# A change to a kernel

A Trainium2 kernel in Tile for eight cores. Each change is traced through the code before it is run; then its result is given, and at the end why.

## The inputs

From the reference program:

~~~python
kernel_name = 'mk_xattn_seq_d2_seqx_r4_68b0c5'
~~~

The reference program's inputs, by name, type and shape, before any split over the cores:

~~~text
x: bfloat16 [32, 128, 1024]
ctx_4096: bfloat16 [32, 128, 1024]
L0_xattn_wq_rgb: bfloat16 [128, 128]
L0_xattn_wk_rgb: bfloat16 [128, 128]
L0_xattn_wv_rgb: bfloat16 [128, 128]
L0_xattn_wq_point: bfloat16 [128, 128]
L0_xattn_wk_point: bfloat16 [128, 128]
L0_xattn_wv_point: bfloat16 [128, 128]
L0_xattn_proj_r2p: bfloat16 [128, 128]
L0_xattn_proj_p2r: bfloat16 [128, 128]
L1_xattn_Wq: bfloat16 [128, 128]
L1_xattn_bq: bfloat16 [128]
L1_xattn_Wk: bfloat16 [128, 128]
L1_xattn_bk: bfloat16 [128]
L1_xattn_Wv: bfloat16 [128, 128]
L1_xattn_bv: bfloat16 [128]
L1_xattn_Wo: bfloat16 [128, 128]
L1_xattn_bo: bfloat16 [128]
L1_xattn_gn_w: bfloat16 [128]
L1_xattn_gn_b: bfloat16 [128]
~~~

## The kernel

This version passes the check below.

~~~python
import concourse.bass as bass
import concourse.tile as tile
from concourse import mybir
from concourse.libnrt import PhysicalAddress, get_dma_mask_from_physical, logical_to_physical_core_id
BF = mybir.dt.bfloat16
F32 = mybir.dt.float32
AF = mybir.ActivationFunctionType
ALU = mybir.AluOpType
AX = mybir.AxisListType
GROUP = [list(range(8))]
POOL, SP = mybir.EngineType.Pool, mybir.EngineType.SP
PE, DVE, ACT = mybir.EngineType.PE, mybir.EngineType.DVE, mybir.EngineType.Activation
NB, C, L, D = 4, 128, 1024, 16
NEG = -1.0e30
EPS = 1e-5
TRACE = (0, 1, 2, 3)
EARLY = (0,)
PREFILL = ()
SCHEDULE = """
f@512 f@512 f@512 f@512 f@512 0.ya 0.yb 0.yae@V 0.ybe@V 0.xa bq@V 0.GYa 0.xae@V W1 0.GYb hi@V W1e@A 0.xb lo@V
1.M12 0.GXa mh@V 0.xbe@A 0.gye@V 0.M12 W2 0.sbke@V 0.VV 0.M1 0.GXb W2e@A 0.vse@V 0.M2 0.gxe@V 0.S3 1.yt 0.r3@V
0.UU 0.e3@A 0.GXX 1.yte@V 0.ue@A 1.xt 0.gxxe@A 0.c3@V 0.S12 0.n3@A W3 1.xte@V 1.GY W3e@A 0.r12@V 1.GX 1.gye@V
0.e2@A 1.sbke@V P 0.DD 0.e1@A 2.yt 0.cb@V 0.dde@V Pe@A 0.ca@V 0.nb@V 0.Q0 1.gxe@A 0.N0 0.na@V 0.QQ 2.yte@V 1.UU
0.BA 0.qqe@A 0.BB 1.VV 2.xt 0.bbe@A 0.c1e@V 1.vse@V 1.ue@A 0.N1 0.cLe@V 1.M1 0.c1p@V 2.xte@A 1.M2 0.c1q@V 1.S12
0.nte@V 1.S3 2.GY 1.r12@V 1.r3@V 0.ZZ 1.e1@A 2.gye@V 0.O0 1.e3@A 0.s0@V 0.t1@V 1.e2@A 1.ca@V 2.VV 0.tt@V 0.O1
0.v0@A 1.cb@V 1.c3@V 0.AV 1.nb@V 1.na@A 1.n3@V 1.Q0 2.GX 0.v1@A 0.nv@V 0.dwe@V 2.sbke@V 0.ln@A 1.BA 2.vse@V
1.DD 1.BB 1.GXX 0.rs@A 2.gxe@V 1.dde@A 0.sce@V 1.bbe@A 0.bie@V 1.QQ 1.N0 1.gxxe@A 0.E0@V 2.UU 1.qqe@A 3.yt
1.c1e@V 2.ue@V 1.N1 2.M1 3.yte@A 1.cLe@V 2.M2 1.nte@V 2.S3 3.Q0 2.M12 2.S12 1.c1q@V 1.c1p@V 2.r3@V 1.ZZ 2.r12@V
2.e3@A 1.O0 1.t1@V 2.e2@A 1.s0@V 1.tt@V 1.O1 2.e1@A 2.cb@V 2.c3@V 1.AV 2.nb@V 2.n3@A 2.ca@V 3.GY 1.nv@V 1.dwe@V
1.ln@A 2.DD 2.na@V 3.xt 3.gye@A 2.dde@V 1.rs@A 1.bie@V 2.BA 2.BB 3.VV 1.sce@V 2.GXX 2.bbe@A 3.vse@V 1.E1@A
1.E0@V 2.Q0 2.QQ 3.M12 2.qqe@A 3.xte@V 3.M1 2.gxxe@A 2.N0 2.N1 2.c1e@V 2.nte@V 3.GX 2.cLe@V 2.c1p@V 2.c1q@V
3.sbke@V 2.ZZ 3.gxe@A 3.M2 3.UU 2.t1@V 3.S3 2.O0 2.s0@V 3.ue@A 2.tt@V 3.S12 3.r3@V 2.AV 3.r12@V 3.e3@A 2.O1
2.nv@V 3.e2@A 3.c3@V 2.dwe@V 3.GXX 3.n3@V 2.ln@A 3.cb@V 3.e1@A 3.DD 3.nb@V 2.rs@A 3.dde@A 3.ca@V 2.bie@V
3.gxxe@A 3.QQ 3.na@A 2.sce@V 3.N0 2.E0@V 2.E1@A 3.BA 3.BB g@512 g@512 3.qqe@A 3.bbe@V 3.c1e@V 3.N1 3.cLe@V
g@512 3.c1p@V 3.c1q@V 3.nte@V 3.O0 3.ZZ 3.O1 3.t1@V 3.s0@V 3.tt@V g@512 3.AV 3.dwe@V 3.nv@V 3.ln@A 3.rs@A
3.sce@V 3.bie@V 3.E0@V 3.E1@A
"""
def input_shard_spec():
    s = (("core_a", "core_b", "hbm"), None, None)
    return {"x": s, "ctx_4096": s}
def route(arm, r):
    phys = logical_to_physical_core_id(arm.logical - arm.logical % 8 + r, arm.node_id_4)
    pa = PhysicalAddress.from_phys(phys, node_id=arm.node_id_4)
    return dict(pid=pa.pnc, routing_id=pa.rid, dma_engine_mask=get_dma_mask_from_physical(arm.pa.phys, phys))
ARRIVALS = (
    ((1,), (2,), (4,), (3,), (5,), (6,), (7,)),
    ((1,), (2,), (3,), (4,), (5,), (6,), (7,)),
    ((1, 2), (3, 4), (5,), (6,), (7,)),
    ((1, 2), (3, 4), (5,), (6,), (7,)),
)
def sem_of(b, r):
    return sum(map(len, ARRIVALS[:b])) + next(i for i, g in enumerate(ARRIVALS[b]) if r in g)
def col(ap):
    return ap.rearrange("(p o) -> p o", o=1)
def row(ap):
    return ap.rearrange("(o p) -> o p", o=1)
def flat2(ap):
    return ap.rearrange("p a c -> p (a c)")
def kernel(tc, ins, outs):
    nc = tc.nc
    x, y, out = ins["x"], ins["ctx_4096"], outs[0]
    L0 = lambda n: ins["L0_xattn_" + n]
    L1 = lambda n: ins["L1_xattn_" + n]
    s1, s3 = D ** -0.5, C ** -0.5
    V, S, T, G, Y = nc.vector, nc.scalar, nc.tensor, nc.gpsimd, nc.sync
    with (
        tc.sbuf_pool(name="const", bufs=1) as cp,
        tc.sbuf_pool(name="io", bufs=1) as io,
        tc.sbuf_pool(name="junk", bufs=2) as jp,
        tc.psum_pool(name="pst", bufs=2) as pst,
        tc.psum_pool(name="psc", bufs=6) as psc,
    ):
        yt = [io.tile([C, L], BF, name=f"y{b}") for b in range(NB)]
        xt = [io.tile([C, L], BF, name=f"x{b}") for b in range(NB)]
        ot = [io.tile([C, L], BF, name=f"o{b}") for b in range(NB)]
        recv = [[io.tile([C, L], BF, name=f"recv{b}_{r}") for r in range(1, 8)] for b in range(NB)]
        xyT = [cp.tile([C, 8, 258], BF, name=f"xyT{i}") for i in range(NB)]
        warm = cp.tile([C, 512], BF, name="warm")
        V.memset(warm[:], 0.0)
        for t in xyT:
            V.memset(t[:, :, 128:129], 1.0)
        ident = cp.tile([C, C], BF, name="ident")
        G.memset(ident[:], 1.0)
        G.affine_select(out=ident[:], in_=ident[:], pattern=[[-1, C]], compare_op=ALU.is_equal, fill=0.0, base=0, channel_multiplier=1)
        W = {}
        def load(eng, name, src):
            t = cp.tile([C, C], BF, name="w_" + name)
            eng.dma_start(out=t[:], in_=src)
            W[name] = t
        bqc = cp.tile([C, 1], BF, name="bqc")
        bqL = cp.tile([C, 1], F32, name="bqL")
        bqb = cp.tile([C, C], BF, name="bqb")
        bkb = cp.tile([C, C], BF, name="bkb")
        bvc = cp.tile([C, 1], BF, name="bvc")
        prm = cp.tile([C, 3], BF, name="prm")
        S.preload_act_table_set("natural_log_exp_and_others")
        for t, src in ((yt[0], y), (xt[0], x)):
            for q, h in ((Y, slice(0, 512)), (S, slice(512, 1024))):
                q.dma_start(out=t[:, h], in_=src[0, :, h])
        load(Y, "wq", L1("Wq")[:, :])
        load(S, "wk", L1("Wk")[:, :])
        G.dma_start(out=bqc[:], in_=col(L1("bq")))
        G.dma_start(out=bkb[:], in_=row(L1("bk")).broadcast_to([C, C]))
        G.dma_start(out=bqb[:], in_=row(L1("bq")).broadcast_to([C, C]))
        load(Y, "wqr", L0("wq_rgb")[:, :])
        load(Y, "wkr", L0("wk_rgb")[:, :])
        load(Y, "wkp", L0("wk_point")[:, :])
        load(Y, "wqp", L0("wq_point")[:, :])
        Y.dma_start(out=yt[1][:], in_=y[1])
        Y.dma_start(out=xt[1][:], in_=x[1])
        load(Y, "wo", L1("Wo")[:, :])
        load(Y, "wv", L1("Wv")[:, :])
        load(Y, "pp", L0("proj_p2r")[:, :])
        load(Y, "pr", L0("proj_r2p")[:, :])
        load(Y, "wvp", L0("wv_point")[:, :])
        load(Y, "wvr", L0("wv_rgb")[:, :])
        for b in range(2, NB):
            Y.dma_start(out=yt[b][:], in_=y[b])
            Y.dma_start(out=xt[b][:], in_=x[b])
        maskb = cp.tile([C, 8, 16], BF, name="maskb")
        G.memset(maskb[:], 0.0)
        G.affine_select(out=maskb[:], in_=maskb[:], pattern=[[-16, 8], [0, 16]], compare_op=ALU.is_ge, fill=NEG, base=0, channel_multiplier=1)
        G.affine_select(out=maskb[:], in_=maskb[:], pattern=[[16, 8], [0, 16]], compare_op=ALU.is_ge, fill=NEG, base=15, channel_multiplier=-1)
        mrow = flat2(maskb[:])
        G.dma_start(out=bvc[:], in_=col(L1("bv")))
        for i, n in enumerate(["bo", "gn_w", "gn_b"]):
            G.dma_start(out=prm[:, i:i + 1], in_=col(L1(n)))
        avg = cp.tile([C, C], F32, name="avg")
        G.memset(avg[:], 1.0 / (C * L))
        epsc = cp.tile([C, 1], F32, name="epsc")
        G.memset(epsc[:], EPS)
        ii = cp.tile([C, 2, C], BF, name="ii")
        for i in range(2):
            G.tensor_copy(out=ii[:, i, :], in_=ident[:])
        prm32 = cp.tile([C, 3], F32, name="prm32")
        G.tensor_copy(out=prm32[:], in_=prm[:])
        bo32, gw32, gb32 = (prm32[:, i:i + 1] for i in range(3))
        mhi = cp.tile([C, C], BF, name="mhi")
        klo = cp.tile([C, C], BF, name="klo")
        hi = cp.tile([C, C], BF, name="hi")
        def group(*mms):
            for p, q in zip(mms, mms[1:]):
                tc.add_manual_dep(q.ins, p.ins.name, mybir.DependencyInfo(mybir.DependencyClass.NoSync, mybir.DependencyReason.DATA), reason="bank order")
        def mm(out, lhsT, rhs, start=False, stop=True):
            return T.matmul(out=out, lhsT=lhsT, rhs=rhs, start=start, stop=stop, skip_group_check=True)
        def bank():
            return psc.tile([C, 512], F32, name="psc", tag="psc")
        def tbank():
            return pst.tile([C, 8, C], BF, name="psT", tag="psT")
        def copy(eng, out, in_):
            (S.copy if eng == "A" else V.tensor_copy)(out=out, in_=in_)
        def scaled(eng, out, in_, k):
            if eng == "A":
                S.mul(out=out, in_=in_, mul=k)
            else:
                V.tensor_scalar(out=out, in0=in_, scalar1=k, scalar2=None, op0=ALU.mult)
        K = {}
        WG = dict(W1=("wq", "wk"), W2=("wqr", "wkr", "wqp", "wkp"), W3=("pp", "pr", "wo", "wv"))
        for names in WG.values():
            t = cp.tile([C, len(names), C], BF, name="wT_" + names[0])
            K[names[0]] = t
            for i, n in enumerate(names):
                K[n + "T"] = t[:, i, :]
        wvP = cp.tile([C, 2, C], BF, name="wvP")
        class Const:
            pass
        for g, names in WG.items():
            def pe(self, eng, g=g, names=names):
                ps = tbank()
                setattr(self, "ps" + g, ps)
                for i, n in enumerate(names):
                    T.transpose(out=ps[:, i, :], in_=W[n][:], identity=ident[:])
            def ev(self, eng, g=g, names=names):
                copy(eng, K[names[0]][:], getattr(self, "ps" + g)[:, 0:len(names), :])
            setattr(Const, g, pe)
            setattr(Const, g + "e", ev)
        class Consts(Const):
            def __init__(self):
                self.dps = bank()
            def f(self, eng):
                T.matmul(out=self.dps[:, 0:int(eng)], lhsT=warm[:, 0:128], rhs=warm[:, 0:int(eng)], start=True, stop=True)
            def g(self, eng):
                T.matmul(out=bank()[:, 0:int(eng)], lhsT=warm[:, 0:128], rhs=warm[:, 0:int(eng)], start=True, stop=True)
            def bq(self, eng):
                V.tensor_scalar(out=bqL[:], in0=bqc[:], scalar1=L * s3, scalar2=None, op0=ALU.mult)
            def hi(self, eng):
                V.tensor_scalar(out=hi[:], in0=bkb[:], scalar1=bqL[:], scalar2=None, op0=ALU.mult)
            def lo(self, eng):
                V.scalar_tensor_tensor(out=klo[:], in0=bkb[:], scalar=bqL[:], in1=hi[:], op0=ALU.mult, op1=ALU.subtract)
            def mh(self, eng):
                V.tensor_tensor(out=mhi[:], in0=mrow, in1=hi[:], op=ALU.add)
            def P(self, eng):
                self.pps = bank()
                T.matmul(out=self.pps[:, 0:128], lhsT=K["wvT"], rhs=W["pp"][:], start=True, stop=True)
                T.matmul(out=self.pps[:, 128:256], lhsT=K["wvT"], rhs=W["pr"][:], start=True, stop=True)
            def Pe(self, eng):
                copy(eng, flat2(wvP[:]), self.pps[:, 0:256])
        class Batch:
            def __init__(self, b):
                self.b, self.yx = b, xyT[b]
                t = lambda shape, dt, n: cp.tile(shape, dt, name=f"{n}{b}")
                self.gy, self.gx = (t([C, 129], BF, n) for n in ("gy", "gx"))
                self.gxxs, self.vs, self.sbk, self.dd = (t([C, C], BF, n) for n in ("gxx", "vs", "sbk", "dd"))
                self.u, self.bb, self.qq, self.nt = (t([C, 2, C], BF, n) for n in ("u", "bb", "qq", "nt"))
                self.a, self.an = (t([C, 3, C], BF, n) for n in ("a", "an"))
                self.c1, self.cL, self.c2, self.cc, self.tmp = (t([C, 1], F32, n)[:] for n in ("c1", "cL", "c2", "cc", "tmp"))
                self.nm, self.r, self.ri, self.stt = (t([C, 3], F32, n) for n in ("nm", "r", "ri", "stt"))
                self.fin = t([C, 8], F32, "fin")
                self.n1, self.n2 = self.nt[:, 0, :], self.nt[:, 1, :]
                self.sx, self.sy = self.gx[:, 128:129], self.gy[:, 128:129]
                self.t = {}
                self.o = [None, None]
                self.ob = None
                self.qmm = []
            def tr(self, key, src, lo, hi):
                ps = self.t[key] = tbank()
                for k in range(lo, hi):
                    T.transpose(out=ps[:, k - lo, :], in_=src[:, k * C:(k + 1) * C], identity=ident[:])
            def tre(self, eng, key, base, lo, hi):
                copy(eng, self.yx[:, lo:hi, base:base + 128], self.t[key][:, 0:hi - lo, :])
            def yt(self, eng): self.tr("yt", yt[self.b], 0, 8)
            def xt(self, eng): self.tr("xt", xt[self.b], 0, 8)
            def yte(self, eng): self.tre(eng, "yt", 0, 0, 8)
            def xte(self, eng): self.tre(eng, "xt", 129, 0, 8)
            def ya(self, eng): self.tr("ya", yt[self.b], 0, 4)
            def yb(self, eng): self.tr("yb", yt[self.b], 4, 8)
            def xa(self, eng): self.tr("xa", xt[self.b], 0, 4)
            def xb(self, eng): self.tr("xb", xt[self.b], 4, 8)
            def yae(self, eng): self.tre(eng, "ya", 0, 0, 4)
            def ybe(self, eng): self.tre(eng, "yb", 0, 4, 8)
            def xae(self, eng): self.tre(eng, "xa", 129, 0, 4)
            def xbe(self, eng): self.tre(eng, "xb", 129, 4, 8)
            def gram(self, ps, l, r0, r1, lo=0, hi=8):
                for k in range(lo, hi):
                    T.matmul(out=ps[:, 0:r1 - r0], lhsT=self.yx[:, k, l:l + 128], rhs=self.yx[:, k, r0:r1], start=k == 0, stop=k == 7)
            def GY(self, eng):
                self.gps = bank()
                self.gram(self.gps, 0, 0, 129)
            def GYa(self, eng):
                self.gps = bank()
                self.gram(self.gps, 0, 0, 129, 0, 4)
            def GYb(self, eng): self.gram(self.gps, 0, 0, 129, 4, 8)
            def gye(self, eng):
                scaled(eng, self.gy[:], self.gps[:, 0:129], s3)
            def sbke(self, eng):
                if eng == "A":
                    S.activation(out=self.sbk[:], in_=bkb[:], func=AF.Copy, scale=self.sy)
                else:
                    V.tensor_scalar(out=self.sbk[:], in0=bkb[:], scalar1=self.sy, scalar2=None, op0=ALU.mult)
            def GX(self, eng):
                self.xps = bank()
                self.gram(self.xps, 129, 0, 129)
            def GXa(self, eng):
                self.xps = bank()
                self.gram(self.xps, 129, 0, 129, 0, 4)
            def GXb(self, eng): self.gram(self.xps, 129, 0, 129, 4, 8)
            def gxe(self, eng):
                scaled(eng, self.gx[:], self.xps[:, 0:129], s3)
            def GXX(self, eng):
                self.xxps = bank()
                self.gram(self.xxps, 129, 129, 257)
            def gxxe(self, eng):
                scaled(eng, self.gxxs[:], self.xxps[:, 0:128], s3)
            def M1(self, eng):
                self.s3 = bank()
                T.matmul(out=self.s3[:, 0:128], lhsT=ident[:], rhs=klo[:], start=True, stop=False)
                T.matmul(out=self.s3[:, 0:128], lhsT=ident[:], rhs=mhi[:], start=False, stop=False)
            def M2(self, eng):
                T.matmul(out=self.s3[:, 0:128], lhsT=K["wqT"], rhs=self.sbk[:], start=False, stop=False)
            def VV(self, eng):
                self.vps = bank()
                T.matmul(out=self.vps[:, 0:128], lhsT=self.gy[:, 0:128], rhs=K["wqT"], start=True, stop=True)
            def vse(self, eng):
                V.scalar_tensor_tensor(out=self.vs[:], in0=bqb[:], scalar=self.sy, in1=self.vps[:, 0:128], op0=ALU.mult, op1=ALU.add)
            def S3(self, eng):
                T.matmul(out=self.s3[:, 0:128], lhsT=self.vs[:], rhs=K["wkT"], start=False, stop=True)
            def UU(self, eng):
                self.ups = bank()
                T.matmul(out=self.ups[:, 0:256], lhsT=self.gx[:, 0:128], rhs=flat2(K["wqr"][:, 0:2, :]), start=True, stop=True)
            def ue(self, eng):
                scaled(eng, flat2(self.u[:]), self.ups[:, 0:256], s1 / s3)
            def M12(self, eng):
                self.s12 = bank()
                self.ms = [mm(self.s12[:, 0:128], ident[:], mrow, start=True), mm(self.s12[:, 128:256], ident[:], mrow)]
            def S12(self, eng):
                group(*self.ms, mm(self.s12[:, 0:128], self.u[:, 0, :], K["wkpT"]), mm(self.s12[:, 128:256], K["wqpT"], self.u[:, 1, :]))
            def r3(self, eng):
                V.tensor_reduce(out=self.nm[:, 2:3], in_=self.s3[:, 0:128], axis=AX.X, op=ALU.max, negate=True)
            def r12(self, eng):
                V.tensor_reduce(out=self.nm[:, 0:2], in_=self.s12[:, 0:256].rearrange("p (a c) -> p a c", a=2), axis=AX.X, op=ALU.max, negate=True)
            def soft(self, i, ps):
                S.activation(out=self.a[:, i, :], in_=ps, func=AF.Exp, bias=self.nm[:, i:i + 1], scale=1.0, accum_out=self.r[:, i:i + 1])
            def e3(self, eng): self.soft(2, self.s3[:, 0:128])
            def e1(self, eng): self.soft(0, self.s12[:, 0:128])
            def e2(self, eng): self.soft(1, self.s12[:, 128:256])
            def norm(self, eng, i):
                if eng == "A":
                    S.activation(out=self.an[:, i, :], in_=self.a[:, i, :], func=AF.Copy, scale=self.ri[:, i:i + 1])
                else:
                    V.tensor_scalar(out=self.an[:, i, :], in0=self.a[:, i, :], scalar1=self.ri[:, i:i + 1], scalar2=None, op0=ALU.mult)
            def c3(self, eng): V.reciprocal(out=self.ri[:, 2:3], in_=self.r[:, 2:3])
            def c12(self, eng): V.reciprocal(out=self.ri[:, 0:2], in_=self.r[:, 0:2])
            def ca(self, eng): V.reciprocal(out=self.ri[:, 0:1], in_=self.r[:, 0:1])
            def cb(self, eng): V.reciprocal(out=self.ri[:, 1:2], in_=self.r[:, 1:2])
            def n3(self, eng): self.norm(eng, 2)
            def na(self, eng): self.norm(eng, 0)
            def nb(self, eng): self.norm(eng, 1)
            def DD(self, eng):
                self.dps = bank()
                T.matmul(out=self.dps[:, 0:128], lhsT=self.an[:, 2, :], rhs=K["woT"], start=True, stop=True)
            def dde(self, eng):
                copy(eng, self.dd[:], self.dps[:, 0:128])
            def BA(self, eng):
                self.bps = bank()
                self.ba = mm(self.bps[:, 0:128], self.an[:, 0, :], W["wvp"][:], start=True)
            def BB(self, eng):
                group(self.ba, mm(self.bps[:, 128:256], self.an[:, 1, :], W["wvr"][:]))
            def bbe(self, eng):
                copy(eng, flat2(self.bb[:]), self.bps[:, 0:256])
            def Q0(self, eng):
                self.qps = bank()
                self.qmm = [mm(self.qps[:, 0:256], ident[:], flat2(K["pp"][:, 0:2, :]), start=True)]
            def QQ(self, eng):
                pre = bool(self.qmm)
                if not pre:
                    self.qps = bank()
                group(
                    *self.qmm,
                    mm(self.qps[:, 0:128], wvP[:, 0, :], self.dd[:], start=not pre),
                    mm(self.qps[:, 128:256], wvP[:, 1, :], self.dd[:]),
                    mm(self.qps[:, 256:257], self.dd[:], bvc[:]),
                )
            def qqe(self, eng):
                if self.qmm:
                    copy(eng, flat2(self.qq[:]), self.qps[:, 0:256])
                else:
                    V.tensor_tensor(out=flat2(self.qq[:]), in0=self.qps[:, 0:256], in1=flat2(K["pp"][:, 0:2, :]), op=ALU.add)
            def c1e(self, eng):
                V.tensor_tensor(out=self.c1, in0=self.qps[:, 256:257], in1=bo32, op=ALU.add)
            def cLe(self, eng):
                V.tensor_scalar(out=self.cL, in0=self.c1, scalar1=float(L), scalar2=None, op0=ALU.mult)
            def N0(self, eng):
                self.nps = bank()
                pre = [mm(self.nps[:, 0:256], ident[:], flat2(ii[:]), start=True)] if self.b in PREFILL else []
                self.nmm = pre + [mm(self.nps[:, 0:128], W["wv"][:], self.dd[:], start=not pre), mm(self.nps[:, 128:256], W["wv"][:], self.dd[:])]
                group(*self.nmm)
            def N1(self, eng):
                group(
                    self.nmm[-1],
                    mm(self.nps[:, 0:128], self.bb[:, 1, :], self.qq[:, 1, :]),
                    mm(self.nps[:, 128:256], self.bb[:, 0, :], self.qq[:, 0, :]),
                )
            def nte(self, eng):
                if self.b in PREFILL:
                    copy(eng, flat2(self.nt[:]), self.nps[:, 0:256])
                else:
                    V.tensor_tensor(out=flat2(self.nt[:]), in0=self.nps[:, 0:256], in1=flat2(ii[:]), op=ALU.add)
            def ZZ(self, eng):
                self.zps = z = bank()
                if self.b in TRACE:
                    gxy = self.gx[:, 0:128]
                    group(
                        mm(z[:, 128:256], gxy, self.n1, start=True),
                        mm(z[:, 0:1], self.n1, self.sx),
                        mm(z[:, 128:256], gxy, self.n1),
                        mm(z[:, 0:1], self.n2, self.sy),
                        mm(z[:, 128:256], self.gy[:, 0:128], self.n2),
                        mm(z[:, 256:384], self.gxxs[:], self.n1),
                    )
                else:
                    T.matmul(out=z[:, 0:1], lhsT=self.n1, rhs=self.sx, start=True, stop=False)
                    T.matmul(out=z[:, 0:1], lhsT=self.n2, rhs=self.sy, start=False, stop=True)
            def s0(self, eng):
                V.scalar_tensor_tensor(out=self.stt[:, 0:1], in0=self.zps[:, 0:1], scalar=1.0 / s3, in1=self.cL, op0=ALU.mult, op1=ALU.add)
            def c1p(self, eng):
                V.tensor_scalar(out=self.c2, in0=self.c1, scalar1=2.0 / s3, scalar2=None, op0=ALU.mult)
            def c1q(self, eng):
                V.tensor_tensor(out=self.cc, in0=self.c1, in1=self.cL, op=ALU.mult)
            def t1(self, eng):
                V.tensor_scalar(out=self.tmp, in0=self.zps[:, 0:1], scalar1=self.c2, scalar2=self.cc, op0=ALU.mult, op1=ALU.add)
            def tt(self, eng):
                junk = jp.tile([C, 2, C], BF, name="junk")
                V.tensor_tensor_reduce(out=junk[:], in0=self.zps[:, 128:384].rearrange("p (a c) -> p a c", a=2), in1=self.nt[:, ::-1, :], scale=1.0 / s3, scalar=self.tmp, op0=ALU.mult, op1=ALU.add, accum_out=self.stt[:, 1:2])
            def om(self, h):
                ps = self.o[h] = bank()
                sl = slice(h * 512, (h + 1) * 512)
                T.matmul(out=ps[:], lhsT=self.n1, rhs=xt[self.b][:, sl], start=True, stop=False)
                T.matmul(out=ps[:], lhsT=self.n2, rhs=yt[self.b][:, sl], start=False, stop=True)
            def O0(self, eng): self.om(0)
            def O1(self, eng): self.om(1)
            def sq(self, h):
                junk = jp.tile([C, 512], BF, name="junksq")
                S.activation(out=junk[:], in_=self.o[h][:], func=AF.Square, bias=self.c1, scale=1.0, accum_out=self.stt[:, 1 + h:2 + h])
            def q0(self, eng): self.sq(0)
            def q1(self, eng): self.sq(1)
            def AV(self, eng):
                T.matmul(out=self.zps[:, 400:402], lhsT=avg[:], rhs=self.stt[:, 0:2], start=True, stop=True)
                if self.b not in TRACE:
                    mm(self.zps[:, 401:402], avg[:], self.stt[:, 2:3])
                self.mean, self.e2 = self.zps[:, 400:401], self.zps[:, 401:402]
                self.nvar, self.lnv, self.rstd, self.dw, self.sc, self.bi = (self.fin[:, i:i + 1] for i in range(6))
            def nv(self, eng):
                V.tensor_scalar(out=self.nvar, in0=self.mean, scalar1=self.mean, scalar2=self.e2, op0=ALU.mult, op1=ALU.subtract)
            def ln(self, eng):
                S.activation(out=self.lnv, in_=self.nvar, func=AF.Ln, scale=-1.0, bias=epsc[:])
            def dwe(self, eng):
                V.tensor_scalar(out=self.dw, in0=self.c1, scalar1=self.mean, scalar2=gw32, op0=ALU.subtract, op1=ALU.mult)
            def rs(self, eng):
                S.activation(out=self.rstd, in_=self.lnv, func=AF.Exp, scale=-0.5)
            def sce(self, eng):
                V.tensor_scalar(out=self.sc, in0=self.rstd, scalar1=gw32, scalar2=None, op0=ALU.mult)
            def bie(self, eng):
                V.tensor_scalar(out=self.bi, in0=self.rstd, scalar1=self.dw, scalar2=gb32, op0=ALU.mult, op1=ALU.add)
            def early(self, eng, h):
                if self.ob is None:
                    self.ob = cp.tile([C, L], BF, name=f"ob{self.b}")
                copy(eng, self.ob[:, h * 512:(h + 1) * 512], self.o[h][:])
            def v0(self, eng): self.early(eng, 0)
            def v1(self, eng): self.early(eng, 1)
            def E0(self, eng):
                n = L if self.b in EARLY else 512
                src = self.ob if self.b in EARLY else self.o[0]
                V.tensor_scalar(out=ot[self.b][:, 0:n], in0=src[:, 0:n], scalar1=self.sc, scalar2=self.bi, op0=ALU.mult, op1=ALU.add)
            def E1(self, eng):
                S.activation(out=ot[self.b][:, 512:1024], in_=self.o[1][:], func=AF.Identity, bias=self.bi, scale=self.sc)
        consts = Consts()
        batches = [Batch(b) for b in range(NB)]
        with tc.manual_schedule(engines={PE, DVE, ACT}):
            for item in SCHEDULE.split():
                item, _, eng = item.partition("@")
                b, _, step = item.rpartition(".")
                getattr(batches[int(b)] if b else consts, step)(eng)
        flat = [t[:] for row_ in recv for t in row_]
        with tc.collective(replica_groups=GROUP, shared_outs=flat, sems=sum(map(len, ARRIVALS))) as cc:
            for arm in tc.SwitchCoreId([POOL, SP], n=128):
                me = arm.logical % 8
                if me == 0:
                    cc.wait_entry_barrier(synchronizes=[])
                    masks = {r: bin(get_dma_mask_from_physical(logical_to_physical_core_id(arm.logical + r, arm.node_id_4), arm.pa.phys)).count("1") for r in range(1, 8)}
                    for b in range(NB):
                        nc.sync.dma_start(out=out[b], in_=ot[b][:])
                        for g in ARRIVALS[b]:
                            cc.wait_inc(cc.sems[sem_of(b, g[0])], sum(masks[r] for r in g), acquire=[recv[b][r - 1][:] for r in g])
                            for r in g:
                                nc.sync.dma_start(out=out[r * NB + b], in_=recv[b][r - 1][:])
                else:
                    for b in range(NB):
                        cc.remote_dma(recv[b][me - 1][:], ot[b][:], remote_sem=cc.sems[sem_of(b, me)], **route(arm, 0))
        nc.sync.keepalive_nop([nc.sync.lower_ap(t[0:1, 0:1]) for row_ in recv for t in row_])
        nc.sync.clobber_nop([nc.sync.lower_ap(t[0:1, 0:1]) for t in ot])
~~~

## The check

Each version is built for the chip and then run in the instruction-level simulator with its race detector on. The run must end, and the outputs must be finite and agree with the reference within bounds. A version can fail by a data race, a semaphore race, a deadlock, NaN or inf, wrong values, a read of memory that it has not written, or a refusal by the build. The simulator fills memory that was never written with NaN and refuses most reads of bytes that still belong to an earlier tile. Tile gives a tile its slot at its first write; tiles of one tag take their slots in the order in which the code first writes them, while other ready work may be reordered; a deadlock over slots is found when the kernel is built.

## Change 1, to the kernel above

~~~diff
--- before.py
+++ after.py
@@ -4,6 +4,7 @@
 from concourse.libnrt import PhysicalAddress, get_dma_mask_from_physical, logical_to_physical_core_id
 BF = mybir.dt.bfloat16
 F32 = mybir.dt.float32
+SF = mybir.dt.float32r
 AF = mybir.ActivationFunctionType
 ALU = mybir.AluOpType
 AX = mybir.AxisListType
@@ -15,25 +16,26 @@
 EPS = 1e-5
 TRACE = (0, 1, 2, 3)
 EARLY = (0,)
+OWN1 = 6
 PREFILL = ()
 SCHEDULE = """
-f@512 f@512 f@512 f@512 f@512 0.ya 0.yb 0.yae@V 0.ybe@V 0.xa bq@V 0.GYa 0.xae@V W1 0.GYb hi@V W1e@A 0.xb lo@V
-1.M12 0.GXa mh@V 0.xbe@A 0.gye@V 0.M12 W2 0.sbke@V 0.VV 0.M1 0.GXb W2e@A 0.vse@V 0.M2 0.gxe@V 0.S3 1.yt 0.r3@V
-0.UU 0.e3@A 0.GXX 1.yte@V 0.ue@A 1.xt 0.gxxe@A 0.c3@V 0.S12 0.n3@A W3 1.xte@V 1.GY W3e@A 0.r12@V 1.GX 1.gye@V
-0.e2@A 1.sbke@V P 0.DD 0.e1@A 2.yt 0.cb@V 0.dde@V Pe@A 0.ca@V 0.nb@V 0.Q0 1.gxe@A 0.N0 0.na@V 0.QQ 2.yte@V 1.UU
-0.BA 0.qqe@A 0.BB 1.VV 2.xt 0.bbe@A 0.c1e@V 1.vse@V 1.ue@A 0.N1 0.cLe@V 1.M1 0.c1p@V 2.xte@A 1.M2 0.c1q@V 1.S12
-0.nte@V 1.S3 2.GY 1.r12@V 1.r3@V 0.ZZ 1.e1@A 2.gye@V 0.O0 1.e3@A 0.s0@V 0.t1@V 1.e2@A 1.ca@V 2.VV 0.tt@V 0.O1
-0.v0@A 1.cb@V 1.c3@V 0.AV 1.nb@V 1.na@A 1.n3@V 1.Q0 2.GX 0.v1@A 0.nv@V 0.dwe@V 2.sbke@V 0.ln@A 1.BA 2.vse@V
-1.DD 1.BB 1.GXX 0.rs@A 2.gxe@V 1.dde@A 0.sce@V 1.bbe@A 0.bie@V 1.QQ 1.N0 1.gxxe@A 0.E0@V 2.UU 1.qqe@A 3.yt
-1.c1e@V 2.ue@V 1.N1 2.M1 3.yte@A 1.cLe@V 2.M2 1.nte@V 2.S3 3.Q0 2.M12 2.S12 1.c1q@V 1.c1p@V 2.r3@V 1.ZZ 2.r12@V
-2.e3@A 1.O0 1.t1@V 2.e2@A 1.s0@V 1.tt@V 1.O1 2.e1@A 2.cb@V 2.c3@V 1.AV 2.nb@V 2.n3@A 2.ca@V 3.GY 1.nv@V 1.dwe@V
-1.ln@A 2.DD 2.na@V 3.xt 3.gye@A 2.dde@V 1.rs@A 1.bie@V 2.BA 2.BB 3.VV 1.sce@V 2.GXX 2.bbe@A 3.vse@V 1.E1@A
-1.E0@V 2.Q0 2.QQ 3.M12 2.qqe@A 3.xte@V 3.M1 2.gxxe@A 2.N0 2.N1 2.c1e@V 2.nte@V 3.GX 2.cLe@V 2.c1p@V 2.c1q@V
-3.sbke@V 2.ZZ 3.gxe@A 3.M2 3.UU 2.t1@V 3.S3 2.O0 2.s0@V 3.ue@A 2.tt@V 3.S12 3.r3@V 2.AV 3.r12@V 3.e3@A 2.O1
-2.nv@V 3.e2@A 3.c3@V 2.dwe@V 3.GXX 3.n3@V 2.ln@A 3.cb@V 3.e1@A 3.DD 3.nb@V 2.rs@A 3.dde@A 3.ca@V 2.bie@V
-3.gxxe@A 3.QQ 3.na@A 2.sce@V 3.N0 2.E0@V 2.E1@A 3.BA 3.BB g@512 g@512 3.qqe@A 3.bbe@V 3.c1e@V 3.N1 3.cLe@V
-g@512 3.c1p@V 3.c1q@V 3.nte@V 3.O0 3.ZZ 3.O1 3.t1@V 3.s0@V 3.tt@V g@512 3.AV 3.dwe@V 3.nv@V 3.ln@A 3.rs@A
-3.sce@V 3.bie@V 3.E0@V 3.E1@A
+f@512 f@512 f@512 f@512 f@512 0.ya 0.yb 0.yae@A f@256 0.ybe@V 0.xa bq@V W1 0.xae@A 0.GYa hi@V W1e@A 0.GYb lo@V
+0.M12 0.xb mh@V 0.gye@V 0.GXa 0.xbe@A W2 0.sbke@V 0.VV 0.M1 0.M2 1.M1 W2e@A 0.vse@V 0.GXb 0.S3 1.yt 0.gxe@A
+0.r3@V 0.UU 0.e3@A 1.yte@V 1.xt 0.ue@A 0.GXX 0.c3@V 1.xte@A 0.n3@V 0.S12 W3 0.gxxe@V 0.r1@V 1.GY 0.r2@V W3e@V
+1.GX 0.e2@A 1.gye@V 0.e1@A 0.cb@V 0.DD 1.sbke@V P 2.yt 0.dde@V Pe@A 0.ca@V 0.nb@V 0.na@A 1.gxe@V 0.Q0 0.QQ
+2.yte@V 0.N0 0.BA 0.qqe@A 0.BB 1.VV 1.UU 0.bbe@A 1.M2 1.vse@V 2.xt 1.ue@A 0.c1e@V 0.cLe@V 0.c1p@V 0.N1 1.S3
+2.xte@A 1.M12 0.nte@V 1.S12 2.GY 0.c1q@V 1.r3@V 1.r12@V 0.Z0 1.e3@A 0.ZZ 0.s0@V 0.O1 0.t1@V 1.e1@A 1.c3@V
+0.tt@V 1.e2@A 0.O0 1.ca@V 0.v1@A 1.n3@V 1.cb@V 2.gye@V 0.AV 1.DD 1.nb@V 0.v0@A 2.GX 0.nv@V 0.dwe@V 0.ln@A
+2.sbke@V 2.VV 1.GXX 1.dde@A 1.na@V 0.rs@A 2.vse@V 2.gxe@A 0.sce@A 0.bie@V 1.N0 2.UU 1.gxxe@A 1.Q0 0.E0@V 1.QQ
+2.ue@A 1.BA 1.BB 2.M12 1.qqe@A 2.Q0 2.S12 1.bbe@A 2.M1 1.c1e@V 2.M2 2.r12@V 2.S3 1.N1 2.GXX 2.r3@V 2.e2@A
+1.cLe@V 1.nte@V 3.M1 2.e3@A 3.yt 1.c1q@V 2.cb@V 1.c1p@V 2.e1@A 2.nb@V 2.c3@V 2.gxxe@V 1.Z0 2.n3@A 1.ZZ 2.ca@V
+1.t1@V 1.O1 2.na@A 1.s0@V 1.tt@V 3.yte@A 2.DD 2.BA 2.BB 1.AV 2.dde@V 3.xt 1.dwe@V 2.bbe@A 1.nv@V 1.O0 1.ln@A
+3.xte@V 1.rs@A 2.QQ 2.N0 1.sce@A 1.bie@V 3.GY 2.qqe@A 1.E0@V 1.E1@A 2.N1 2.c1e@V 3.gye@A 2.nte@V 3.GX 2.cLe@V
+2.c1p@V 2.c1q@V 3.sbke@V 3.VV 2.Z0 3.gxe@A 2.ZZ 3.vse@V 3.M2 2.t1@V 3.UU 2.O1 2.s0@V 2.tt@V 3.ue@A 3.S3 3.Q0
+2.AV 3.r3@V 3.M12 3.S12 2.dwe@V 3.GXX 3.e3@A 2.nv@V 3.r12@V 2.ln@A 2.O0 3.c3@V 2.rs@A 3.n3@V 3.e2@A 2.sce@V
+2.bie@V 3.DD 3.e1@A g@512 g@512 g@512 3.cb@V 2.E0@V 2.E1@A 3.ca@V 3.dde@A 3.nb@V 3.na@A 3.QQ 3.N0 3.gxxe@A 3.BA
+3.c1e@V 3.BB g@512 3.cLe@V 3.qqe@A 3.bbe@V 3.c1q@V 3.c1p@V 3.N1 g@512 3.nte@V 3.Z0 3.ZZ 3.t1@V 3.O0 3.s0@V
+3.tt@V 3.AV 3.O1 3.nv@V 3.dwe@V 3.ln@A 3.rs@A 3.sce@A 3.bie@V 3.E1@A 3.E0@V
 """
 def input_shard_spec():
     s = (("core_a", "core_b", "hbm"), None, None)
@@ -125,8 +127,8 @@
         G.dma_start(out=bvc[:], in_=col(L1("bv")))
         for i, n in enumerate(["bo", "gn_w", "gn_b"]):
             G.dma_start(out=prm[:, i:i + 1], in_=col(L1(n)))
-        avg = cp.tile([C, C], F32, name="avg")
-        G.memset(avg[:], 1.0 / (C * L))
+        avg = cp.tile([C, C], SF, name="avg")
+        G.memset(avg[:].bitcast(F32), 1.0 / (C * L))
         epsc = cp.tile([C, 1], F32, name="epsc")
         G.memset(epsc[:], EPS)
         ii = cp.tile([C, 2, C], BF, name="ii")
@@ -204,7 +206,8 @@
                 self.u, self.bb, self.qq, self.nt = (t([C, 2, C], BF, n) for n in ("u", "bb", "qq", "nt"))
                 self.a, self.an = (t([C, 3, C], BF, n) for n in ("a", "an"))
                 self.c1, self.cL, self.c2, self.cc, self.tmp = (t([C, 1], F32, n)[:] for n in ("c1", "cL", "c2", "cc", "tmp"))
-                self.nm, self.r, self.ri, self.stt = (t([C, 3], F32, n) for n in ("nm", "r", "ri", "stt"))
+                self.nm, self.r, self.ri = (t([C, 3], F32, n) for n in ("nm", "r", "ri"))
+                self.stt = t([C, 3], SF, "stt")
                 self.fin = t([C, 8], F32, "fin")
                 self.n1, self.n2 = self.nt[:, 0, :], self.nt[:, 1, :]
                 self.sx, self.sy = self.gx[:, 128:129], self.gy[:, 128:129]
@@ -286,8 +289,12 @@
                 group(*self.ms, mm(self.s12[:, 0:128], self.u[:, 0, :], K["wkpT"]), mm(self.s12[:, 128:256], K["wqpT"], self.u[:, 1, :]))
             def r3(self, eng):
                 V.tensor_reduce(out=self.nm[:, 2:3], in_=self.s3[:, 0:128], axis=AX.X, op=ALU.max, negate=True)
-            def r12(self, eng):
-                V.tensor_reduce(out=self.nm[:, 0:2], in_=self.s12[:, 0:256].rearrange("p (a c) -> p a c", a=2), axis=AX.X, op=ALU.max, negate=True)
+            def rowmax(self, i, n):
+                ps = self.s12[:, i * 128:(i + n) * 128].rearrange("p (a c) -> p a c", a=n)
+                V.tensor_reduce(out=self.nm[:, i:i + n], in_=ps, axis=AX.X, op=ALU.max, negate=True)
+            def r12(self, eng): self.rowmax(0, 2)
+            def r1(self, eng): self.rowmax(0, 1)
+            def r2(self, eng): self.rowmax(1, 1)
             def soft(self, i, ps):
                 S.activation(out=self.a[:, i, :], in_=ps, func=AF.Exp, bias=self.nm[:, i:i + 1], scale=1.0, accum_out=self.r[:, i:i + 1])
             def e3(self, eng): self.soft(2, self.s3[:, 0:128])
@@ -355,21 +362,19 @@
                     copy(eng, flat2(self.nt[:]), self.nps[:, 0:256])
                 else:
                     V.tensor_tensor(out=flat2(self.nt[:]), in0=self.nps[:, 0:256], in1=flat2(ii[:]), op=ALU.add)
+            def Z0(self, eng):
+                self.zps = z = bank()
+                self.zmm = [mm(z[:, 0:1], self.n1, self.sx, start=True), mm(z[:, 0:1], self.n2, self.sy)]
+                group(*self.zmm)
             def ZZ(self, eng):
-                self.zps = z = bank()
-                if self.b in TRACE:
-                    gxy = self.gx[:, 0:128]
-                    group(
-                        mm(z[:, 128:256], gxy, self.n1, start=True),
-                        mm(z[:, 0:1], self.n1, self.sx),
-                        mm(z[:, 128:256], gxy, self.n1),
-                        mm(z[:, 0:1], self.n2, self.sy),
-                        mm(z[:, 128:256], self.gy[:, 0:128], self.n2),
-                        mm(z[:, 256:384], self.gxxs[:], self.n1),
-                    )
-                else:
-                    T.matmul(out=z[:, 0:1], lhsT=self.n1, rhs=self.sx, start=True, stop=False)
-                    T.matmul(out=z[:, 0:1], lhsT=self.n2, rhs=self.sy, start=False, stop=True)
+                z, gxy = self.zps, self.gx[:, 0:128]
+                group(
+                    self.zmm[-1],
+                    mm(z[:, 128:256], gxy, self.n1),
+                    mm(z[:, 128:256], gxy, self.n1),
+                    mm(z[:, 128:256], self.gy[:, 0:128], self.n2),
+                    mm(z[:, 256:384], self.gxxs[:], self.n1),
+                )
             def s0(self, eng):
                 V.scalar_tensor_tensor(out=self.stt[:, 0:1], in0=self.zps[:, 0:1], scalar=1.0 / s3, in1=self.cL, op0=ALU.mult, op1=ALU.add)
             def c1p(self, eng):
@@ -408,7 +413,10 @@
             def rs(self, eng):
                 S.activation(out=self.rstd, in_=self.lnv, func=AF.Exp, scale=-0.5)
             def sce(self, eng):
-                V.tensor_scalar(out=self.sc, in0=self.rstd, scalar1=gw32, scalar2=None, op0=ALU.mult)
+                if eng == "A":
+                    S.activation(out=self.sc, in_=self.rstd, func=AF.Copy, scale=gw32)
+                else:
+                    V.tensor_scalar(out=self.sc, in0=self.rstd, scalar1=gw32, scalar2=None, op0=ALU.mult)
             def bie(self, eng):
                 V.tensor_scalar(out=self.bi, in0=self.rstd, scalar1=self.dw, scalar2=gb32, op0=ALU.mult, op1=ALU.add)
             def early(self, eng, h):
@@ -438,8 +446,11 @@
                     cc.wait_entry_barrier(synchronizes=[])
                     masks = {r: bin(get_dma_mask_from_physical(logical_to_physical_core_id(arm.logical + r, arm.node_id_4), arm.pa.phys)).count("1") for r in range(1, 8)}
                     for b in range(NB):
-                        nc.sync.dma_start(out=out[b], in_=ot[b][:])
-                        for g in ARRIVALS[b]:
+                        if b != 1:
+                            nc.sync.dma_start(out=out[b], in_=ot[b][:])
+                        for i, g in enumerate(ARRIVALS[b]):
+                            if b == 0 and i == OWN1 or b == 1 and i == 0 and OWN1 == len(ARRIVALS[0]):
+                                nc.sync.dma_start(out=out[1], in_=ot[1][:])
                             cc.wait_inc(cc.sems[sem_of(b, g[0])], sum(masks[r] for r in g), acquire=[recv[b][r - 1][:] for r in g])
                             for r in g:
                                 nc.sync.dma_start(out=out[r * NB + b], in_=recv[b][r - 1][:])
~~~

### Trace

1. Hunks in order.
   - `SF = mybir.dt.float32r` is a new dtype name.
   - `OWN1 = 6` is a new constant. `SCHEDULE` is rewritten, with new steps `r1`, `r2`, `Z0`, an `f@256`, and other engines for some steps. It touches tags "psc" (6 slots) and "psT" (2).
   - `avg` becomes float32r, its memset going through `bitcast(F32)`.
   - `stt` becomes a separate [128,3] float32r tile.
   - `r12` is rebuilt on `rowmax`, with `r1` and `r2` as halves.
   - `ZZ` is split: `Z0` allocates the bank and writes column 0, `ZZ` writes 128:384.
   - `sce` gains a ScalarE form.
   - Core 0's store of `out[1]` moves ahead.

2. float32r operands. The only matmul touched is `lhsT=avg[:], rhs=self.stt[:, 0:2]` into `zps[:, 400:402]`. Both inputs are SF, and N=2. The writers of `stt` are `s0` (column 0) and `tt` through `accum_out` (column 1), both through the SF tile. Is `avg` a bad operand because it is filled as F32? The fill is 1/(128·1024) = 2^-17, a power of two, so narrowing the mantissa loses nothing. Column 2 of `stt` is never written, but `if self.b not in TRACE` is false for all four batches, so it is never read. The Trainium skill does not say whether a builder check wants the memset itself typed float32r; this stays a residual risk. As for precision, rounding `stt` costs a small relative error in mean and E[x²], which matters only if they nearly cancel; `avg` averages over C·L elements and nothing printed makes the mean dominate.

3. PSUM group of `Z0`/`ZZ`. `Z0` has `start=True` on z[:,0:1], then accumulates n2·sy. `ZZ` writes 128:256 three times and 256:384 once with no start. As the Trainium skill's PSUM page puts it, the starting matmul clears written bits over the whole 2 KiB bank on the quadrants written; M=128 covers all four. So the first matmul onto 128:256 finds clear bits and overwrites, and the later two add. Could a `ZZ` matmul slip ahead of the start? `group(self.zmm[-1], ...)` chains each after the second `Z0` matmul, and `group(*self.zmm)` chains that after the first. The old chain had `gxy,n1` twice as well, so the sum is the same.

4. Reads of that bank. `t1`, `s0`, `tt` follow `ZZ` in every batch: "0.Z0 1.e3@A 0.ZZ 0.s0@V", "1.Z0 2.n3@A 1.ZZ 2.ca@V 1.t1@V", "2.Z0 3.gxe@A 2.ZZ 3.vse@V 3.M2 2.t1@V", "3.Z0 3.ZZ 3.t1@V". `AV` restarts the bank after all three have been issued; its start clears bits, not data, and Tile orders same-bank accesses of two engines. `nv` and `dwe` follow `AV`, which also sets `self.mean`.

5. psT slots, taken in list order: 0.ya, 0.yb fill both; `0.yae@A` frees one for 0.xa and `0.ybe@V` the other for W1. Then 0.xae precedes 0.xb, W1e precedes W2, 0.xbe and W2e precede 1.yt, 1.yte precedes 1.xt, and 1.xte precedes W3. Later: 2.yt/2.yte, 2.xt/2.xte, 3.yt/3.yte, 3.xt/3.xte. Never more than two are live.

6. psc slots, start. `f` holds one until `f@256`. Then GYa 1, 0.M12 2, gye 1, GXa 2, VV 3, M1 4, 1.M1 5, vse 4, gxe 3, UU 4, e3 3, ue 2, GXX 3, gxxe 2, 1.GY 3, 1.GX 4, 1.gye 3, 0.e1 2, DD 3, P 4, dde 3, Pe 2, 1.gxe 1. Q0, N0, BA give 4; 1.VV, 1.UU reach exactly 6 (s3 of batch 1, qps, nps, bps, vps, ups). No new bank is asked for before `0.bbe`, `1.vse`, `1.ue`, `0.c1e` return it to 2.

7. psc, middle. 1.M12, nte, 2.GY, 0.Z0, O1, O0 peak at 4. Around batch 2: 1.N0, 1.Q0, 1.BA, 2.M12, 2.Q0 make 5; bbe 4, 2.M1 5, c1e 4, 2.GXX 5, nte 4, 3.M1 5, then 2.e3, 2.e1, 2.gxxe bring 2. 1.Z0 3, 1.O1 4, 2.DD 5, 2.BA 6; dde, bbe, then nv with dwe give 3. 1.O0 4, 2.N0 5, 3.GY 6; E0, E1, c1e, gye, nte bring 1.

8. psc, end. 3.GX, 3.VV, 2.Z0 give 4; after gxe, vse, 3.UU, 2.O1, ue there are 3. 3.Q0, 3.M12, 3.GXX reach 6; 3.e3 and 2.nv leave 4. 2.O0 5, 3.DD 6, 3.e1 5. Three `g@512` each take the sixth slot, and each is released by its own matmul, so the next follows on the same engine. 2.E0, 2.E1, 3.dde then leave 2, and the rest stays below 6. Every release precedes its taker in the list, so no cycle over slots forms.

9. Written before read. W1e precedes VV and M2; W2e precedes UU and S12; W3e and Pe precede DD, Q0 and QQ. For batch 1: M1 early, after `lo` and `mh`; sbke before M2; na, nb before BA, BB; cLe before c1q, c1p and c1q before t1. For batch 2: gxxe before ZZ, cb/c3/ca before nb/n3/na. For batch 3: M1 and yte early, xte before GX and GXX, gxxe before ZZ. `0.v1` now precedes `0.v0`; `if self.ob is None` makes the tile in either order, and `0.E0` comes after both. `0.r1` and `0.r2` both precede `0.e2` and `0.e1`, covering columns 0 and 1 of `nm`.

10. `sce@A` is an activation Copy with scale `gw32`, a [128,1] F32 SBUF operand, legal by the same page of ScalarE operand rules as the pointer scales in `norm`. rs on ACT precedes it, and `bie` does not read `sc`. `sce` writes column 4 and `bie` column 5.

11. Stores. For b=0, groups i=0..5 run, then at i=6 `out[1]` is stored before the seventh wait. `OWN1 == len(ARRIVALS[0])` is 6 == 7, false, so b=1 does not repeat it; `b != 1` skips the old place. Could the sync queue block there for ever? For data it waits only for `ot[1]`, written by local `1.E0` and `1.E1`; no peer waits on core 0's stores. Semaphores, counts and acquires are unchanged.

12. Nothing found closes as a fault. The riskiest new access is the unstarted `ZZ` writes into the bank, closed by `group(self.zmm[-1], ...)`; the float32r fill of `avg` is the only build question left. The forecast is a pass.

Verdict before the run: it passes the check (chance of passing: 82 in 100).

### Result

The version was refused by the build.

~~~text
ValueError: Not accumulating in float32! This might be a precision bug. Fix or silence `with nc.allow_low_precision(reason=...):`
~~~

## Trying a fix

Here the build refuses an instruction that accumulates into a type other than float32 without `nc.allow_low_precision`; the message names no line. Change 1 made `stt` float32r, and `tt` gives `accum_out=self.stt[:, 1:2]` to `tensor_tensor_reduce`. That is the likely trigger: the other scheduled accumulations, `soft` into `r` and the row maxima into `nm`, stay F32, and `junk` was already BF in the passing kernel. `sq` has the same slip, though `q0` and `q1` are not in SCHEDULE. The repair chosen here is to supply a float32 accumulator and still give `AV` a float32r operand. Columns 6 and 7 of the F32 tile `fin` are unused. Accumulating there and then copying into `stt` keeps the sum in float32 and converts it openly.

~~~diff
--- before.py
+++ after.py
@@ -386,5 +386,6 @@
             def tt(self, eng):
                 junk = jp.tile([C, 2, C], BF, name="junk")
-                V.tensor_tensor_reduce(out=junk[:], in0=self.zps[:, 128:384].rearrange("p (a c) -> p a c", a=2), in1=self.nt[:, ::-1, :], scale=1.0 / s3, scalar=self.tmp, op0=ALU.mult, op1=ALU.add, accum_out=self.stt[:, 1:2])
+                V.tensor_tensor_reduce(out=junk[:], in0=self.zps[:, 128:384].rearrange("p (a c) -> p a c", a=2), in1=self.nt[:, ::-1, :], scale=1.0 / s3, scalar=self.tmp, op0=ALU.mult, op1=ALU.add, accum_out=self.fin[:, 6:7])
+                V.tensor_copy(out=self.stt[:, 1:2], in_=self.fin[:, 6:7])
             def om(self, h):
                 ps = self.o[h] = bank()
@@ -396,5 +397,6 @@
             def sq(self, h):
                 junk = jp.tile([C, 512], BF, name="junksq")
-                S.activation(out=junk[:], in_=self.o[h][:], func=AF.Square, bias=self.c1, scale=1.0, accum_out=self.stt[:, 1 + h:2 + h])
+                S.activation(out=junk[:], in_=self.o[h][:], func=AF.Square, bias=self.c1, scale=1.0, accum_out=self.fin[:, 6 + h:7 + h])
+                S.copy(out=self.stt[:, 1 + h:2 + h], in_=self.fin[:, 6 + h:7 + h])
             def q0(self, eng): self.sq(0)
             def q1(self, eng): self.sq(1)
~~~

Every accumulator output is now F32, and `stt` is written only by `s0` and a plain copy. Tile orders the copy after the accumulation and before `AV`; no tile, bank or slot is added, and `fin` columns 0 to 5 are untouched. What remains is a fault that this one hid: the memset of `avg` through a bitcast may be refused as a float32r operand, or rounding may shift the variance. The bounds should absorb the rounding. Chance of passing: 77 in 100.

The patched version passed the check.

The run bears out the cause: the accumulator output of `tt` was refused, and the fill of `avg` was not. The `sq` hunk is not proven, as no `q0` or `q1` is scheduled. The patch cures the fault for the check, and was not run on a chip. It keeps the retyping and adds one VectorE copy per batch before `AV`. The value that `AV` reads is still converted to float32r; what the patch keeps in float32 is the output of the accumulation. By the same rule an F32 `stt` with a float32r copy of both columns should also do, but that was not run.

## Why change 1 failed

The rule comes from the message and the two runs: unless the kernel allows it with `nc.allow_low_precision(reason=...)`, the builder wants float32 as the output dtype of an accumulation such as the sum in `tt`, and float32r does not count as that. Before the change `stt` was F32, so the same `tt` line passed. `s0` may write `stt[:, 0:1]` as float32r because that is a plain output and no accumulation; the copy that the patch adds is admitted on the same ground.

On a chip. The build refuses this version, so no program exists and nothing reaches a chip.

The trace in hindsight. Step 2 went wrong. It named the decisive fact, "`tt` through `accum_out`", and then asked only about the fill of `avg`, the unwritten column 2 and the rounding. It treated the new dtype as a question for the matmul's operands and left open no doubt about an accumulating VectorE instruction with a float32r output. Listing the writers of `stt` by kind, plain or accumulating, would have shown the one scheduled accumulation whose output is no longer F32.

Step 12 repeated the error by calling the fill of `avg` the only build question left. That fill is unchanged in the patched version, which passed.

Step 9 has a harmless slip: `Pe@A` stands after `0.DD` in the list, not before it, but `DD` reads only `K["woT"]` among the constants, which `W3e` writes, and `Pe` does precede `0.QQ`, which reads `wvP`. The patched version keeps this schedule, so no fault that the check finds lay in the slots or in the order of the steps.

To carry over. When a change retypes a tile from float32 to float32r, list every instruction that writes it and check each additive `accum_out` or reduce among them against the builder's float32 accumulation check, as well as the matmul that reads it. Either give the accumulation a float32 output or allow the lower precision openly, with a reason.
